# Transformer block: low-rank-adapted attention and top-two expert FFN, Strassen-Winograd products

A Trainium2 kernel in Tile, and a series of changes to it. Each change is traced through the code, then its result is given.

The kernel works on 2048 tokens in two halves of 1024 (`for hf in range(2)`), after a `gen` stage that multiplies weights together into DRAM scratch. Each half runs adapted q, k and v projections, attention, the output projection, and a feed-forward part of seven outer products, each split into two `Quarter` groups. Matrix products use seven multiplications in place of eight: PE fills PSUM banks, ACT and DVE drain them, and Pool makes sums and gathers. Tiles come from tagged slots: `t` has eleven, `w`, `s` and `hw` have two each, and the `x` tags, `sum3` and most others have one. Tile derives every wait, and `manual_schedule` keeps the named engines in code order.

## The inputs

The reference program's inputs, by name, type and shape:

~~~text
x: float32 [32, 64, 1024]
itok_B_0_2: int32 [32]
itok_B_0_7: int32 [32]
L0_cond_W: float32 [1024, 1024]
L0_cond_lora_A: float32 [5, 1024, 32]
L0_cond_lora_B_w: float32 [1024, 32]
L0_attn_w_qkv: float32 [1536, 1024]
L0_attn_b_qkv: float32 [1536]
L0_attn_w_o: float32 [1024, 1024]
L0_attn_b_o: float32 [1024]
L0_cond2_W: float32 [1024, 1024]
L0_cond2_Wr: float32 [8, 1024]
L0_cond2_A: float32 [8, 16, 1024]
L0_cond2_B: float32 [8, 1024, 16]
L0_ffn_W_base: float32 [1024, 1024]
L0_ffn_b_base: float32 [1024]
L0_ffn_W_router: float32 [8, 1024]
L0_ffn_A: float32 [8, 16, 1024]
L0_ffn_B: float32 [8, 1024, 16]
~~~

## The kernel

This version passes the check below. Parts that the changes do not touch are left out, as marked.

~~~python
import math
from contextlib import ExitStack
from functools import partial
import numpy as np
import concourse.bacc as bacc
import concourse.bass as bass
import concourse.tile as tile
from concourse import mybir
from concourse._compat import with_exitstack
from concourse.bass_utils import run_bass_kernel_spmd
F32 = mybir.dt.float32
I32 = mybir.dt.int32
AF = mybir.ActivationFunctionType
ALU = mybir.AluOpType
AX = mybir.AxisListType
P = 128
D = 1024
KC = D // P
B, S = 32, 64
T = B * S
HD, NH, NKV = 32, 32, 8
E, R = 8, 16
NL, LR = 5, 32
TH = T // 2
BH = TH // S
NT = TH // P
NS = TH // 512
BS = 512 // S
WG = 256
NQ = D + 2 * NKV * HD
NF = D + E * R + E
SCALE = 1.0 / math.sqrt(HD)
_C = {}
# ... lines 34 to 48 left out
NCONST = _n
# ... lines 50 to 64 left out
def block_kernel(ctx: ExitStack, tc: tile.TileContext, a, out: bass.AP):
    nc = tc.nc
    PSUM = bass.MemoryType.PSUM
    const = ctx.enter_context(tc.tile_pool(name="const", bufs=1))
    xp = ctx.enter_context(tc.tile_pool(name="xp", bufs=1))
    wp = ctx.enter_context(tc.tile_pool(name="wp", bufs=2))
    scratch = ctx.enter_context(tc.tile_pool(name="scratch", bufs=1, space=bass.MemoryType.DRAM))
    tp = ctx.enter_context(tc.tile_pool(name="tp", bufs=11))
    sm = ctx.enter_context(tc.tile_pool(name="sm", bufs=4))
    psum = ctx.enter_context(tc.tile_pool(name="psum", bufs=5, space=PSUM))
    def ps_tile(name):
        return psum.tile([P, 512], F32, tag="ps", name=name)
    def group_bank(name):
        return psum.tile([P, 512], F32, tag="bank", name=name, bufs=3)
    def tmp(name):
        return tp.tile([P, 512], F32, tag="t", name=name)
    def small(name):
        return sm.tile([P, NT, E], F32, tag="small", name=name, bufs=12)
    late = {}
    cst = const.tile([P, NCONST], F32, tag="consts", name="consts")
# ... lines 85 to 90 left out
    index = const.tile([P, B + B // 2], I32, tag="index", name="index")
    def load_x(hf):
        t = [xp.tile([P, TH], F32, tag=f"x{kc}", name=f"x{kc}_{hf}") for kc in range(KC)]
        for kc in range(KC):
            nc.sync.dma_start(t[kc], a["xT"][kc, :, hf * TH : (hf + 1) * TH])
        return t
# ... lines 97 to 108 left out
    lab = const.tile([P, B], F32, tag="lab", name="lab")
    wrap = const.tile([P, B], F32, tag="wrap", name="wrap")
    rows_of = const.tile([P, B], I32, tag="rows_of", name="rows_of")
    lang = const.tile([P, B // 2], F32, tag="lang", name="lang")
    lbias = const.tile([P, B // 2, E], F32, tag="lbias", name="lbias")
# ... lines 114 to 129 left out
    H = KC // 2
    def by_sequence(m):
        return m.rearrange("p (b t) -> p b t", t=S)
    def weight_sums(w, name, s=None):
        h = w.shape[1] // 2
        a11, a12 = w[:, :h, :P], w[:, h:, :P]
        a21, a22 = w[:, :h, P:], w[:, h:, P:]
        if s is None:
            s = wp.tile([P, 4, h, P], F32, tag="s", name=f"s_{name}")
        nc.gpsimd.tensor_add(s[:, 0], a21, a22)
        nc.gpsimd.tensor_sub(s[:, 1], s[:, 0], a11)
        nc.gpsimd.tensor_sub(s[:, 2], a11, a21)
        nc.gpsimd.tensor_sub(s[:, 3], a12, s[:, 1])
        return s
# ... lines 144 to 155 left out
        def __init__(self, b, n, h, tiles):
            self.b, self.n, self.h, self.tiles = b, n, h, tiles
        def make(self, kc, which=range(4)):
            whole = len(self.b(kc, 0).shape) == 2
            column_sums(
                [t and t[kc] for t in self.tiles],
                lambda i, c: self.b(i * self.h + kc, c),
                lambda t: t[:, : self.n] if whole else by_sequence(t),
                which,
            )
        def __call__(self, j, kc):
            return self.tiles[j][kc][:, : self.n]
    def columns(name, pool, b, n, h=H):
        tiles = [pool.tile([P, h, 512], F32, tag=f"sum{j}", name=f"sum{j}_{name}") for j in range(4)]
        c = Columns(b, n, h, [[t[:, kc, :] for kc in range(h)] for t in tiles])
        c.whole = tiles
        return c
    def all_column_sums(name, pool, b, n):
        t = columns(name, pool, b, n)
        for j in range(4):
            for kc in range(H):
                t.make(kc, (j,))
        return t
    class Group:
        def __init__(self, name, w, s, t, out, extra=None, known=None, bank=group_bank, late=False):
            self.name, self.out, self.extra, self.known, self.late = name, out, extra, known, late
            self.n, self.b, self.new = t.n, t.b, bank
# ... lines 183 to 190 left out
        def right(self, x, kc):
            if x[0] == "t":
                return self.t(int(x[1]) - 1, kc)
            return self.b((int(x[0]) - 1) * self.h + kc, int(x[1]) - 1)
        def bank(self, x):
            return self.new(f"{self.name}_{x}")[:, : self.n]
        def sum(self, x):
            return tmp(f"{self.name}_{x}")[:, : self.n]
        def mult(self, ps, left, right, first=False):
# ... lines 200 to 208 left out
        def more(self, ps, r, c):
            if self.extra is not None:
                for lhs, rhs in self.extra(r, c):
                    nc.tensor.matmul(ps, lhs, rhs, start=False, stop=True, skip_group_check=True)
        def tell(self, r, c, add):
            if self.known is not None:
                self.known(r, c, add)
        def p1(self):
            self.x, self.add10 = self.bank("x"), self.sum("p1")
            self.mult(self.x, "11", "11", True)
            nc.scalar.copy(self.add10, self.x)
            self.tell(1, 0, self.add10)
        def p6(self):
            self.y, self.add01 = self.bank("y"), self.sum("u1")
            self.mult(self.y, "s2", "t2", True)
            nc.vector.tensor_add(self.add01, self.y, self.add10)
            self.tell(0, 1, self.add01)
        def p5(self):
            self.z = self.bank("z")
            self.mult(self.z, "s1", "t1", True)
            if not self.late:
                self.more(self.z, 1, 1)
        def p7(self):
            self.mult(self.y, "s3", "t3")
            self.add11 = self.sum("u2")
            nc.vector.tensor_add(self.add11, self.y, self.add10)
            self.tell(1, 1, self.add11)
        def out11(self):
            self.out(1, 1, self.z, self.add11)
        def p2(self):
            self.mult(self.x, "12", "21")
            if not self.late:
                self.out00()
        def out00(self):
            self.more(self.x, 0, 0)
            self.out(0, 0, self.x, None)
        def p3(self):
            self.mult(self.z, "s4", "22")
            self.more(self.z, 0, 1)
            self.out(0, 1, self.z, self.add01)
        def p4(self):
            self.mult(self.y, "22", "t4")
            if not self.late:
                self.out10()
        def out10(self):
            self.more(self.y, 1, 0)
            self.out(1, 0, self.y, self.add10)
        MAIN = ("p1", "p6", "p5", "p7", "out11", "p2", "p3", "p4")
        EARLY = ("p1", "p2", "p6", "p5", "p7", "out11", "p4", "p3")
        def main(self):
            for step in self.MAIN:
                getattr(self, step)()
        def early(self):
            for step in self.EARLY:
                getattr(self, step)()
    class Quarter(Group):
        def sum(self, x):
            if x != "u1":
                self.pair = tmp(f"{self.name}_{x}")
            at = self.n if x == "u1" else 0
            return self.pair[:, at : at + self.n]
        def begin(self):
            self.p1()
            self.p6()
        def middle(self):
            for step in (self.p5, self.p2, self.p7, self.out11):
                step()
        def end(self):
            self.p4()
            self.p3()
    SEVEN = (
# ... lines 280 to 282 left out
    PRIOR = {"p6": "a", "p2": "a", "p7": "b", "p3": "b", "p4": "c"}
    KEPT = {"p1": "a", "p6": "b", "p7": "c", "p5": "z"}
    OUT = {"p2": (0, 0), "p3": (0, 1), "p4": (1, 0), "p5": (1, 1)}
    class RankGroup(Group):
        def __init__(self, name, w, s, t, out, rank, z_bank=group_bank):
            super().__init__(name, w, s, t, out, late=True)
            self.rank, self.z_bank = rank, z_bank
        def rows(self, ps, r, c, at):
            lhs, rhs = self.rank(r, c, slice(at * LR, (at + 1) * LR))
            nc.tensor.matmul(ps, lhs, rhs, start=False, stop=True, skip_group_check=True)
        def p5(self):
            self.z = self.z_bank(f"{self.name}_z")[:, : self.n]
            self.mult(self.z, "s1", "t1", True)
        def last_rows(self):
            self.rows(self.z, 0, 1, 3)
        def out01(self):
            self.out(0, 1, self.z, self.add01)
# ... lines 300 to 308 left out
        def p4(self):
            self.mult(self.y, "22", "t4")
            self.out(1, 0, self.y, self.add10)
        def p3(self):
            self.mult(self.z, "s4", "22")
        def main(self, begun=0, held=None):
            steps = (
                *(self.p1, self.p6, self.p5, self.p7, self.p2),
                *(lambda: self.together(held), self.p4, self.p3),
            )
            for step in steps[begun:]:
                step()
    def load_w(from_, name):
        w = wp.tile([P, KC, WG], F32, tag="w", name=f"w_{name}")
        nc.sync.dma_start(w, from_)
        return w
    hp = ctx.enter_context(tc.tile_pool(name="hp", bufs=2))
    def gather(to, at):
        nc.gpsimd.indirect_dma_start(
            to, None, a["a1"], bass.IndirectOffsetOnAxis(ap=rows_of[:, at : at + 1], axis=0)
        )
    def gathered(s, new, n):
        tiles = []
        for b0 in range(0, BS, n):
            t = new(f"a1_0_{s}_{b0}")
            for b in range(n):
                gather(t[:, b, :], s * BS + b0 + b)
            tiles.append(t)
        return tiles
    def ranks(hf, s, x, tiles, low):
        n = BS // len(tiles)
        ps = ps_tile(f"h_{hf}_{s}")
        rows = tmp(f"rows_{hf}_{s}")
        def half(i):
            for b in range(BS):
                for g in range(4):
                    kc = i * 4 + g
                    nc.tensor.matmul(
                        ps[g * LR : (g + 1) * LR, b * S : (b + 1) * S],
                        tiles[b // n][:, b % n, kc * LR : (kc + 1) * LR],
                        x[kc][:, (s * BS + b) * S : (s * BS + b + 1) * S],
                        start=(i, b) == (0, 0),
                        stop=i == 1,
                        skip_group_check=True,
                    )
            if i == 1:
                nc.scalar.mul(rows, ps, 0.5)
        def stacked():
            ps = ps_tile(f"low_{hf}_{s}")
            nc.tensor.matmul(ps, stack, rows, start=True, stop=True)
            nc.scalar.copy(low[:, s * 512 : (s + 1) * 512], ps)
        return lambda: half(0), lambda: half(1), stacked
    def new_low(hf):
        return hp.tile([P, TH], F32, tag="hw", name=f"low_{hf}")
    later = []
    def done_later():
        while later:
            later.pop(0)()
    cqkv = scratch.tile([P, KC, NQ], F32, tag="cqkv", name="cqkv")
    cffn = scratch.tile([P, KC, NF], F32, tag="cffn", name="cffn")
    cf7 = scratch.tile([P, 7, 8, 2, 2, P], F32, tag="cf7", name="cf7")
    FACTORS = ("s1", "s2", "11", "21", "12", "22", "s3", "s4")
    b1q = const.tile([P, NQ], F32, tag="b1q", name="b1q")
    b1d = const.tile([P, 5, P], F32, tag="b1d", name="b1d")
    b2s = scratch.tile([P, NF], F32, tag="b2s", name="b2s")
    wos = scratch.tile([P, 8, 4, 2, P], F32, tag="wos", name="wos")
    def differences(dst, src, n):
        v = src[:, : n * 2 * P].rearrange("p (g r o) -> p g r o", r=2, o=P)
        nc.gpsimd.tensor_sub(dst, v[:, :, 0, :], v[:, :, 1, :])
    with tc.tile_pool(name="gen", bufs=1) as gen:
        def low_rows(name, low, right, n, dst, rows=None):
            for at in range(0, n, 512):
                m = min(512, n - at)
# ... lines 382 to 389 left out
                nc.scalar.dma_start(dst[:, at : at + m], rows[:, :m])
        def rank_rows(name, low, right, n, dst):
            banks = {at: ps_tile(f"{name}_{at}") for at in range(0, n, 512)}
            def stacked(at, rows):
                ps = ps_tile(f"{name}s_{at}")
                nc.tensor.matmul(ps, stack, rows, start=True, stop=True)
                nc.scalar.copy(dst[:, at : at + 512], ps)
            def half(i):
                for at, ps in banks.items():
                    for g in range(4):
# ... lines 400 to 404 left out
                    if i == 1:
                        rows = tmp(f"{name}o_{at}")
                        nc.scalar.copy(rows, ps)
                        later.append(lambda at=at, rows=rows: stacked(at, rows))
            return lambda: half(0), lambda: half(1)
        def halves(right, n):
            return lambda kc, c: right[:, kc, c * n // 2 : (c + 1) * n // 2]
        def sums_of(name, right, n):
            t = Columns(halves(right, n), n // 2, H, [None] * 4)
            def make(*which):
                for j in which:
                    s = gen.tile([P, H, 512], F32, tag=f"sum{j}", name=f"sum{j}_{name}")
                    t.tiles[j] = [s[:, kc, :] for kc in range(H)]
                    for kc in range(H):
                        t.make(kc, (j,))
# ... lines 420 to 422 left out
        ):
# ... lines 424 to 426 left out
            def load(g):
                while len(ws) <= min(g, 3):
                    ws.append(load_w(a[inner][which[len(ws)]], f"{name}{len(ws)}"))
            def out(g, r, c, ps, add):
                o = tmp(f"{name}{g}{r}{c}")[:, :h] if kept is None else kept(g, r, c)
                if add is None:
                    nc.scalar.copy(o, ps)
                else:
                    nc.vector.tensor_add(o, ps, add)
                if diagonal and r == c:
                    d = o[:, which[g] * P : (which[g] + 1) * P]
                    nc.vector.tensor_add(d, d, ident)
                if kept is None:
                    nc.scalar.dma_start(dst[:, g + r * H, at + c * h : at + (c + 1) * h], o)
            done = list(order) if order is not None else [(0, step) for step in Group.EARLY]
            done += [(g, step) for g in range(done[-1][0] + 1, 4) for step in Group.MAIN]
            for g, step in done:
                if g not in groups:
                    load(g + 1)
                    s = weight_sums(ws[g], f"{name}{g}")
# ... lines 447 to 450 left out
        wq = gen.tile([P, KC, D], F32, tag="right", name="wq")
        wkv = gen.tile([P, KC, NQ - D], F32, tag="wkv", name="wkv")
        w3 = gen.tile([P, KC, D], F32, tag="right", name="w3")
        w3x = gen.tile([P, KC, NF - D], F32, tag="w3x", name="w3x")
        b1 = gen.tile([P, KC, LR], F32, tag="b1", name="b1")
        w0, w1 = (wp.tile([P, KC, WG], F32, tag="w", name=f"w_cq{g}") for g in range(2))
        first_half, second_half = slice(0, H), slice(H, KC)
        outs = [slice(r * P, (r + 1) * P) for r in range(2)]
        nc.sync.dma_start(w0[:, first_half, outs[0]], a["w1"][0, :, first_half, outs[0]])
        for c in range(2):
            cols = slice(c * D // 2, (c + 1) * D // 2)
# ... lines 462 to 465 left out
        nc.sync.dma_start(w1[:, first_half], a["w1"][1, :, first_half])
        nc.sync.dma_start(w0[:, first_half, outs[1]], a["w1"][0, :, first_half, outs[1]])
        nc.sync.dma_start(w0[:, second_half], a["w1"][0, :, second_half])
        for kc in range(H, KC):
# ... lines 470 to 481 left out
        def gather_first(s):
            tags = iter(("w_os", "s_os"))
            first_pass[s] = gathered(
                s, lambda name: gen.tile([P, 4, KC * LR], F32, tag=next(tags), name=name), 4
            )
        def load_first(w):
            b1q_rows[1]()
            first_pass["x"], first_pass["low"] = load_x(0), new_low(0)
        def first_ranks(s):
            *halves_of_ranks, stacked = ranks(0, s, first_pass["x"], first_pass[s], first_pass["low"])
            for step in halves_of_ranks:
                step()
            later.append(stacked)
            if s == 0:
                gather_first(1)
        def after_first_sum(w):
            done_later()
            for kc in range(H):
                t_cq.make(kc, (3,))
            labels_and_languages()
            gather_first(0)
        def load_kv(w):
            nc.sync.dma_start(wkv, a["wqkv"][:, :, D:])
            done_later()
# ... lines 506 to 526 left out
        def load_w3(w):
            nc.sync.dma_start(w3, a["w3"][:, :, :D])
            nc.sync.dma_start(w3x, a["w3"][:, :, D:])
# ... lines 530 to 540 left out
        b2 = hp.tile([P, TH], F32, tag="hw", name="b2").rearrange("p (k o) -> p k o", o=P)
        nc.sync.dma_start(b2, a["b2"])
        def narrow(g, w):
            for r in range(2):
                ps = ps_tile(f"cx{g}{r}")
                for kc in range(KC):
# ... lines 547 to 549 left out
                    )
                o = tmp(f"cx{g}{r}")[:, : NF - D]
                nc.scalar.copy(o, ps[:, : NF - D])
                nc.scalar.dma_start(cffn[:, (0, 2, 1, 3)[g] + r * H, D:], o)
        def wo_sums(*ns):
            for n in ns:
                wo = gen.tile([P, H, WG], F32, tag="w_os", name=f"w_os{n}")
                nc.sync.dma_start(wo, a["wo"][n % 4, :, n // 4 * H : (n // 4 + 1) * H, :])
                s = gen.tile([P, 4, 2, P], F32, tag="s_os", name=f"s_os{n}")
                weight_sums(wo, None, s)
                nc.gpsimd.dma_start(wos[:, n], s)
        cf = gen.tile([P, 2, 2, 2, 512], F32, tag="wkv", name="cf")
        at_of = {left: n for n, (_, left, _) in enumerate(SEVEN)}
        def block_of(left):
            r, k = int(left[0]) - 1, int(left[1]) - 1
            return [cf[:, i, k, r, :] for i in range(2)]
        sums_of_cf = {}
        def level_one(kappa, j, x, y, op):
            s = [tmp(f"cfs{kappa}{j}{i}") for i in range(2)]
            for i in range(2):
                op(s[i], x[i], y[i])
            sums_of_cf[j] = s
        def level_two(kappa, left, x):
            def pairs(v):
                return v.rearrange("p (s o) -> p s o", s=2)
            a11, a21, a12, a22 = (pairs(v)[:, i] for v in x for i in range(2))
            s, t = (tmp(f"cft{kappa}{left}{i}") for i in range(2))
            s1, s2, s3, s4 = (pairs(v)[:, i] for v in (s, t) for i in range(2))
            nc.vector.tensor_add(s1, a21, a22)
# ... lines 579 to 606 left out
        def first_w(w):
            narrow(2, w)
            first_pass["w4"] = load_w(cqkv[:, :, 4 * WG : 5 * WG], "qk04")
# ... lines 610 to 631 left out
        b2f_rows = gen.tile([P, 2, 512], F32, tag="w3x", name="b2f_rows")
        for half in range(2):
            at = slice(half * 512, (half + 1) * 512)
            low_rows(f"b2f{half}", b2, w3[:, :, at], 512, b2s[:, at], b2f_rows[:, half])
        first_pass["w0"] = load_w(cqkv[:, :, :WG], "qk00")
    late["logits"] = const.tile([P, KC, 32], F32, tag="wr", name="wr")
    nc.sync.dma_start(late["logits"], a["wr2"])
    in_order.close()
    def load_late():
        nc.sync.dma_start(late["logits"][:, :, E : 2 * E], cffn[:, :, NF - E :])
    def gates_of(n, hf, lgv, more):
        nm = f"r{n}_{hf}"
        def wide(v):
            return v.unsqueeze(2).to_broadcast([P, NT, E])
        def one(name):
            return sm.tile([P, NT], F32, tag="one", name=f"{name}{nm}", bufs=10)
# ... lines 648 to 662 left out
        l2 = small(f"l2{nm}")
        nc.vector.scalar_tensor_tensor(l2, oh1, -3e38, l1, ALU.mult, ALU.add)
        m2, oh2 = first_max(l2, 2)
        e = one("e")
        nc.vector.tensor_sub(e, m2, m1)
        nc.scalar.activation(e, e, AF.Exp)
        g1 = one("g1")
        nc.vector.tensor_scalar(g1, e, 0.5, 0.5, ALU.mult, ALU.add)
        nc.vector.reciprocal(g1, g1)
        g2 = one("g2")
# ... lines 673 to 676 left out
        gates = late["pool"].tile([P, NT, E, R], F32, tag="gates", name=f"gates{nm}")
        nc.gpsimd.tensor_copy(gates, oh1.unsqueeze(3).to_broadcast([P, NT, E, R]))
        return gates
    def gates_turned(n, hf, gates):
        nm, turned = f"r{n}_{hf}", []
        for s in range(NS):
            gp = ps_tile(f"gp{nm}_{s}")
            for i in range(4):
                nc.tensor.transpose(
                    gp[:, i * P : (i + 1) * P],
                    gates[:, s * 4 + i, :, :].rearrange("p e r -> p (e r)"),
                    ident,
                )
            gs = tmp(f"gs{nm}_{s}")
            nc.scalar.copy(gs, gp)
            turned.append(gs)
        return turned
    def scaled(n, hf, h, gs):
        nm = f"r{n}_{hf}"
        both = hp.tile([P, TH], F32, tag="hw", name=f"hw{nm}")
        hw = [both[:, s * 512 : (s + 1) * 512] for s in range(NS)]
        for s in range(NS):
            nc.vector.tensor_mul(hw[s], h[s], gs[s])
        return hw
    def scoped(name, bufs=1, side="left"):
        return pools.enter_context(tc.tile_pool(name=name, bufs=bufs, side=side, reuse_waits="tile"))
    def new_q(hf):
        return scoped(f"q{hf}").tile([P, 2, BH, 4, S], F32, tag="q", name=f"q_{hf}")
    for hf in range(2):
        x = first_pass["x"] if hf == 0 else load_x(hf)
        def x_half(kc, c, x=x):
            return x[kc].rearrange("p (b c t) -> p b c t", c=2, t=S)[:, :, c, :]
        if hf == 0:
            pools = ExitStack()
            q = new_q(0)
        else:
            pools, q = next_pools, next_q
        act = scoped(f"act{hf}")
        ep = scoped(f"e{hf}", 8)
        attention, pools = pools, ExitStack()
        xt = all_column_sums(f"x{hf}", scoped(f"sums_x{hf}"), x_half, 512)
        if hf == 0:
            low = first_pass["low"]
        else:
            low = new_low(hf)
            a1 = q[:, 1].rearrange("p b m t -> p b (m t)")
            tiles = [a1[:, s * BS : (s + 1) * BS] for s in range(NS)]
            steps = [ranks(hf, s, x, tiles[s : s + 1], low) for s in range(NS)]
            first_halves, second_halves, sums = zip(*steps)
        def low_half(c, low=low):
            return low.rearrange("p (b c t) -> p b c t", c=2, t=S)[:, :, c, :]
        k = act.tile([P, 2, BH, S], F32, tag="k", name=f"k_{hf}")
        v = act.tile([P, NT, NKV * HD], F32, tag="v", name=f"v_{hf}")
        def rope(oc, s, raw):
            bs = slice(s, BH, 2)
            dst = q[:, oc // 4, bs, oc % 4, :] if oc < KC else k[:, oc - KC, bs, :]
            c3 = cos.unsqueeze(1).to_broadcast([P, BS, S])
            s3 = sin.unsqueeze(1).to_broadcast([P, BS, S])
            t2 = tmp(f"t2_{hf}_{oc}_{s}")
            rv, t2v = by_sequence(raw), by_sequence(t2)
            nc.vector.stream_shuffle(t2, raw, [i ^ 1 for i in range(32)])
            nc.gpsimd.tensor_mul(rv, rv, c3)
            nc.vector.tensor_mul(t2v, t2v, s3)
            rotated()
            unfinished.append((dst, rv, t2v))
        unfinished = []
        def rotated():
            while unfinished:
                nc.vector.tensor_add(*unfinished.pop())
        def qk_pair(g, z_bank=group_bank):
            w = first_pass.pop(f"w{g}", None)
            if w is None:
                w = load_w(cqkv[:, :, g * WG : (g + 1) * WG], f"qk{hf}{g}")
            def out(r, c, ps, add):
                oc = 2 * g + r
                raw = tmp(f"raw_{hf}_{oc}_{c}")
                bias = bqk[:, oc : oc + 1]
                if add is None:
                    nc.scalar.activation(raw, ps, AF.Identity, bias=bias)
                else:
                    nc.vector.scalar_tensor_tensor(raw, ps, bias, add, ALU.add, ALU.add)
                rope(oc, c, raw)
            def rank(r, c, rows):
                b = b1d[rows, g, :] if (r, c) == (0, 1) else b1q[rows, (2 * g + r) * P : (2 * g + r + 1) * P]
                return b, low_half(c)[rows]
            return RankGroup(f"qk{hf}{g}", w, weight_sums(w, f"qk{hf}{g}"), xt, out, rank, z_bank)
        begun = {}
        def v_ranks(*ts):
            for at, t in enumerate(ts):
                begun[t] = group_bank(f"v_{hf}_{t}")[:, :WG]
                rows = slice(at * LR, (at + 1) * LR)
                nc.tensor.matmul(
                    begun[t],
                    low[rows, t * P : (t + 1) * P],
                    b1q[rows, 5 * WG :],
                    start=True,
# ... lines 773 to 785 left out
        def v_out(t):
            nc.vector.tensor_add(v[:, t, :], begun.pop(t), bv)
# ... lines 788 to 803 left out
        def per_key(v):
            return v.rearrange("p (n t) -> p n t", t=S)
        def wide(v):
            return v.unsqueeze(2).to_broadcast([P, 8, S])
        def masked(u, sc=None, js=range(4)):
            sc = sc or scores(u)
            for j in js:
                e = ep.tile([P, 512], F32, tag="e", name=f"e_{hf}_{u}_{j}")
# ... lines 812 to 815 left out
        def maxima(u, js=range(4)):
            for j in js:
                ev = per_key(units[u][j])
                top = sm.tile([P, 8], F32, tag="top", name=f"top_{hf}_{u}_{j}", bufs=6)
                nc.vector.tensor_reduce(top, ev, AX.X, ALU.max)
                nc.gpsimd.tensor_sub(ev, ev, wide(top))
        def normalised(u):
            for e in units[u]:
                nc.scalar.activation(e, e, AF.Exp, scale=SCALE)
            for two in range(2):
                tot = sm.tile([P, 2, 8], F32, tag="tot", name=f"tot_{hf}_{u}_{two}", bufs=4)
                es = [per_key(e) for e in units[u][2 * two : 2 * two + 2]]
                for i in range(2):
                    nc.vector.tensor_reduce(tot[:, i], es[i], AX.X, ALU.add)
                nc.vector.reciprocal(tot, tot)
                for i in range(2):
                    nc.gpsimd.tensor_mul(es[i], es[i], wide(tot[:, i]))
        def turned(u):
            turned = []
            for j, e in enumerate(units.pop(u)):
# ... lines 836 to 838 left out
                ws = wsp.tile([P, 512], F32, tag="ws", name=f"ws_{hf}_{u}_{j}")
# ... lines 840 to 842 left out
        def values(u, turned, bank=ps_tile):
# ... lines 844 to 856 left out
            for b in range(2):
# ... lines 858 to 860 left out
                )
        pair = qk_pair(4)
        if hf == 0:
            pair.p1()
        else:
            with tc.manual_schedule(engines={mybir.EngineType.PE}):
                for do in first_halves:
                    do()
                pair.p1()
                for do in second_halves + (pair.p6,) + sums:
                    do()
        pair.main(1 + hf)
        for g in (0, 1):
            held, pair = pair, qk_pair(g, (ps_tile, group_bank)[g])
            pair.main(held=held)
        pair.last_rows()
        pair.out01()
        if hf == 0:
            load_late()
        def o_columns(G):
            return lambda kc, c: q[:, G, c::2, kc, :]
        def o_load(G, p):
            nm = f"o{hf}{G}{p}"
            w = wp.tile([P, 2, H, WG], F32, tag="w", name=f"w_{nm}")
            s = wp.tile([P, 2, 4, 2, P], F32, tag="s", name=f"s_{nm}")
# ... lines 886 to 889 left out
        def o_sums(G, tiles, u0, u1):
            b0, b1 = 2 * (u0 % 4), 2 * (u1 - 1) % 8 + 2
            def b(i, c, kcs):
                return q[:, G, 2 * b0 + c : 2 * b1 : 2, 2 * i + kcs.start : 2 * i + kcs.stop, :]
            for kcs in [slice(0, 2)] if not isinstance(tiles[0], list) else [slice(0, 1), slice(1, 2)]:
                def cols(t):
                    if isinstance(t, list):
                        return by_sequence(t[kcs.start]).unsqueeze(2)[:, b0:b1]
                    return t.rearrange("p k (b t) -> p b k t", t=S)[:, b0:b1]
                column_sums(tiles, lambda i, c: b(i, c, kcs), cols)
        def o_pairs(G, p, ws, t, banks):
# ... lines 901 to 903 left out
            def group(i):
                g = 2 * p + i
                def known(r, c, add):
                    if last:
                        xo = x_half(g + r * H, c)
                        nc.gpsimd.tensor_add(xo, xo, by_sequence(add))
                def out_o(r, c, ps, add):
                    xo = x_half(g + r * H, c)
                    bias = bo[:, g + r * H : g + r * H + 1]
                    to, more = (xo, xo) if last or add is None else (by_sequence(add), by_sequence(add))
                    if G == 0:
                        nc.vector.scalar_tensor_tensor(to, by_sequence(ps), bias, more, ALU.add, ALU.add)
                    else:
                        nc.vector.tensor_add(to, by_sequence(ps), more)
                    if to is not xo:
                        nc.gpsimd.tensor_add(xo, xo, to)
                return Group(f"{nm}{i}", w[:, i], s[:, i], t, out_o, None, known, banks[i])
            return [group(i) for i in range(2)]
        with tc.manual_schedule():
            rotated()
            pair, held = qk_pair(2), None
            for u in range(2):
                g = pair
                g.p1()
                g.p6()
# ... lines 929 to 939 left out
                if u == 0:
                    held, pair = g, qk_pair(3, ps_tile)
                else:
                    wv = load_w(cqkv[:, :, 5 * WG :], f"v{hf}")
# ... lines 944 to 953 left out
            t0 = [sums.tile([P, 2, 512], F32, tag=f"sum{j}", name=f"sum{j}_o{hf}0") for j in range(4)]
# ... lines 955 to 981 left out
            for u in range(4, 8):
# ... lines 983 to 985 left out
                if u == 7:
                    t1 = [
                        [ep.tile([P, 512], F32, tag="e", name=f"sumo{hf}{j}{kc}") for kc in range(2)]
# ... lines 989 to 1016 left out
            pools.close()
            yp = scoped(f"sums_y{hf}", side="right")
            xt = columns(f"y{hf}", yp, x_half, 512)
            for p in range(2):
                for step in ("p1", "p6", "p5", "p7", "p2", "out11", "p4", "p3"):
                    for o in pairs:
                        getattr(o, step)()
                    if p == 1 and step in ("p5", "out11"):
                        xt.make(("p5", "out11").index(step))
                pairs = o_pairs(1, 1, wo1, ot, (group_bank, ps_tile))
            attention.close()
        gathers = []
        if hf == 0:
# ... lines 1030 to 1032 left out
            for b in range(BH):
                gathers.append(partial(gather, next_q[:, 1, b].rearrange("p m t -> p (m t)"), BH + b))
        late["pool"] = fp = scoped(f"ffn{hf}", side="right")
        b2f = fp.tile([P, NF], F32, tag="b2f", name=f"b2f_{hf}")
        nc.sync.dma_start(b2f, b2s)
        b3 = fp.tile([P, D], F32, tag="b3", name=f"b3_{hf}")
        nc.sync.dma_start(b3, a["b3"])
        bd = fp.tile([P, 2, 10, P], F32, tag="bd", name=f"bd_{hf}")
        for kc in range(2, H):
            xt.make(kc)
        def right_of(right):
            if right[0] == "t":
                t = xt.whole[1 if right == "t4" else int(right[1]) - 1]
                return lambda kc, c: t[:, kc, c * 256 : (c + 1) * 256]
            k, c0 = int(right[0]) - 1, int(right[1]) - 1
            return lambda kc, c: x_half(k * H + kc, c0)[:, c * 4 : c * 4 + 4]
        def inner_columns(n):
            right = SEVEN[n][2]
            s = wp.tile([P, 2, 4, 2, P], F32, tag="s", name=f"s_f{hf}{n}")
# ... lines 1052 to 1067 left out
        def logit_rows(c):
            rows = ps_tile(f"lgrows_{hf}_{c}")
            for kc in range(KC):
                at = kc % 4 * 32
                nc.tensor.matmul(
                    rows[at : at + 32],
                    late["logits"][:, kc, :],
                    x_half(kc, c),
                    start=(kc < 4),
                    stop=(kc >= 4),
                )
            rs = tmp(f"lgs_{hf}_{c}")
            nc.scalar.copy(rs, rows)
            return rs
# ... lines 1082 to 1089 left out
                    stop=True,
                )
        w = wp.tile([P, KC, WG], F32, tag="w", name=f"w_h{hf}")
        nc.sync.dma_start(w[:, :, :P], a["a2"])
        nc.sync.dma_start(w[:, :, P:], cffn[:, :, D : D + P])
        h = {}
        def out_h(r, c, ps, add):
            h[r, c] = tmp(f"h{hf}{r}{c}")
            if add is None:
                nc.scalar.copy(h[r, c], ps)
            else:
                nc.vector.tensor_add(h[r, c], ps, add)
        experts_b = (b2f, b3)
        for i, b in enumerate(experts_b):
            bc = b[:, :D].rearrange("p (o c) -> p o c", c=P)
            nc.gpsimd.tensor_sub(bd[:, i, 0:4], bc[:, 0:4], bc[:, 4:8])
            nc.gpsimd.tensor_sub(bd[:, i, 4:6], bc[:, 0:2], bc[:, 2:4])
            nc.gpsimd.tensor_sub(bd[:, i, 6:8], bc[:, 4:6], bc[:, 6:8])
            nc.gpsimd.tensor_sub(bd[:, i, 8:10], bd[:, i, 4:6], bd[:, i, 6:8])
        hw, acc, ring = {}, {}, []
        def accumulator(x):
            pool, tag = {"a": (yp, "sum3"), "b": (fp, "b"), "z": (yp, "sum2"), "c": (None, None)}[x]
            acc[x] = acc["a"] if x == "c" else pool.tile([P, 4, 512], F32, tag=tag, name=f"{x}_f{hf}")
        def quarter(n, q):
            step, _, _ = SEVEN[n]
            if len(ring) < 2:
                ring.append(wp.tile([P, KC, WG], F32, tag="w", name=f"w_f{hf}{q}"))
            w = ring[q].rearrange("p s (k o) -> p s k o", o=P)
            for part in (slice(0, 3), slice(4, 8)):
                nc.sync.dma_start(
                    w[:, part].rearrange("p s k o -> p (s k) o"),
                    cf7[:, n, part, :, q].rearrange("p s k o -> p (s k) o"),
                )
            prior, kept = acc.get(PRIOR.get(step)), acc.get(KEPT.get(step))
            r, c = OUT.get(step, (None, None))
            outs = {}
            def part(t, m, half):
                return t[:, 2 * q + m, half * 256 : (half + 1) * 256]
            def known(m, half, add):
                if prior is not None:
                    to = part(prior if kept is None else kept, m, half)
                    nc.gpsimd.tensor_add(to, part(prior, m, half), add)
            def out_f(m, half, ps, add):
                if prior is not None:
                    add = part(prior if kept is None or add is None else kept, m, half)
                if kept is not None:
                    if add is None:
                        nc.scalar.copy(part(kept, m, half), ps)
                    else:
                        nc.vector.tensor_add(part(kept, m, half), ps, add)
                    return
                oc = 4 * r + q + 2 * m
                both = m in outs
                if not outs and q:
                    outs["pair"] = fp.tile([P, 2, 512], F32, tag="gates", name=f"o_{hf}_{step}")
                if not both:
                    outs[m] = outs["pair"][:, m] if q else tmp(f"o_{hf}_{oc}_{c}")
                o = outs[m][:, half * 256 : (half + 1) * 256]
                nc.vector.scalar_tensor_tensor(o, ps, bb[:, oc : oc + 1], add, ALU.add, ALU.add)
                if both:
                    nc.scalar.dma_start(out[oc, :, hf, c, :], outs[m])
            def extra(m, half):
                differs = (m, half) == (0, 1)
                for i, b in enumerate(experts_b):
                    if step == "p3":
                        lhs = bd[:, i, 8 + q if differs else q + 2 * m]
                    elif differs:
                        lhs = bd[:, i, 4 + 2 * r + q]
                    else:
                        oc = 4 * r + q + 2 * m
                        lhs = b[:, oc * P : (oc + 1) * P]
                    yield lhs, hw[i][c][:, half * 256 : (half + 1) * 256]
            group = Quarter(
                f"f{hf}{n}{q}",
                {name: w[:, i] for i, name in enumerate(FACTORS)},
                None, ts[n], out_f, extra if step in OUT else None, known, (group_bank, ps_tile)[q],
            )
            group.n_q = n, q
            return group
        def finish(group):
            group.end()
            n, q = group.n_q
            if SEVEN[n][0] == "p5":
                for m in range(2):
                    z, b, oc = (acc[x][:, 2 * q + m] for x in "zb"), None, 4 + q + 2 * m
                    z, b = z
                    nc.gpsimd.tensor_add(b, b, z)
                    o = tmp(f"o_{hf}_{oc}_1")
                    nc.vector.scalar_tensor_tensor(
                        o, z, bb[:, oc : oc + 1], acc["c"][:, 2 * q + m], ALU.add, ALU.add
                    )
                    nc.scalar.dma_start(out[oc, :, hf, 1, :], o)
        with tc.manual_schedule(engines={mybir.EngineType.PE, mybir.EngineType.Pool}):
            rs = [logit_rows(c) for c in range(2)]
            group = Group(f"h{hf}", w, weight_sums(w, f"h{hf}"), xt, out_h)
            group.p1()
            for c in range(2):
                logits(c, rs[c])
            lgv = lg[:, : NT * 2 * E].rearrange("p (t n e) -> p t n e", n=2, e=E)
            lg3 = small(f"lg3_{hf}")
            nc.vector.tensor_copy(lg3, lgv[:, :, 1, :])
            gates2 = gates_of("2", hf, lgv[:, :, 0, :], lbias[:, hf * NT : (hf + 1) * NT, :])
            for step in ("p2", "p6", "p5", "p7", "out11"):
                getattr(group, step)()
            ts[0] = inner_columns(0)
            gs = gates_turned("2", hf, gates2)
            group.p4()
            group.p3()
            hw[0] = scaled("2", hf, [h[0, c] for c in range(2)], gs)
            last = None
            for n in range(7):
                step = SEVEN[n][0]
                if step in KEPT:
                    accumulator(KEPT[step])
# ... lines 1204 to 1207 left out
                for r in range(2):
                    group = quarter(n, r)
                    group.begin()
                    for _ in range((0, 2, 2, 2, 5, 3, 2)[n]):
                        if gathers:
                            gathers.pop(0)()
                    if last is not None:
                        finish(last)
                    group.middle()
                    if r == 0 and n < 6:
                        ts[n + 1] = inner_columns(n + 1)
                    last = group
# ... lines 1220 to 1239 left out
def _paired(w):
    return w.reshape(KC, P, 2, 4, P).transpose(3, 1, 0, 2, 4).reshape(4, P, KC, 2 * P)
def _chunked(w):
    return w.reshape(KC, P, -1).transpose(1, 0, 2)
def _by_member(w):
    s = w.shape[1:]
    return w.reshape(2, 4, 4, HD, *s).swapaxes(1, 2).reshape(-1, *s)
# ... lines 1247 to 1266 left out
):
# ... lines 1268 to 1271 left out
    arrays = {
        "consts": np.concatenate(
            [constants()[:, : _C["biases"].start], bias.reshape(-1, P).T, np.tile(bqkv[D + 256 :], (P, 1))], 1
        ),
        "index": np.concatenate(
            [
                np.tile(n(itok_B_0_2), (P, 1)),
# ... lines 1279 to 1301 left out
    aps = {
        name[3:]: nc.dram_tensor(name, v.shape, mybir.dt.from_np(v.dtype), kind="ExternalInput").ap()
        for name, v in arrays.items()
    }
    out = nc.dram_tensor("outT", (KC, P, 2, 2, 512), F32, kind="ExternalOutput").ap()
    with tile.TileContext(nc) as tc:
        block_kernel(tc, aps, out)
    r = run_bass_kernel_spmd(nc, [arrays], core_ids=[0])
# ... lines 1310 to 1312 left out
~~~

## The check

Each version is built for the chip and then run in the instruction-level simulator with its race detector on. The run must end, and the outputs must be finite and agree with the reference within bounds. A version can fail by a data race (a PSUM bank conflict among them), a semaphore race, a deadlock, NaN or inf, wrong values, a read of memory that it has not written, or a refusal by the build. The simulator fills memory that was never written with NaN and refuses most reads of bytes that still belong to an earlier tile. Tile gives a tile its slot at its first write; tiles of one tag take their slots in the order in which the code first writes them, while other ready work may be reordered; a deadlock over slots is found when the kernel is built.

## Change 1, to the kernel above

~~~diff
--- before.py
+++ after.py
@@ -1140,10 +1140,8 @@
                     return
                 oc = 4 * r + q + 2 * m
                 both = m in outs
-                if not outs and q:
-                    outs["pair"] = fp.tile([P, 2, 512], F32, tag="gates", name=f"o_{hf}_{step}")
                 if not both:
-                    outs[m] = outs["pair"][:, m] if q else tmp(f"o_{hf}_{oc}_{c}")
+                    outs[m] = tmp(f"o_{hf}_{oc}_{c}")
                 o = outs[m][:, half * 256 : (half + 1) * 256]
                 nc.vector.scalar_tensor_tensor(o, ps, bb[:, oc : oc + 1], add, ALU.add, ALU.add)
                 if both:
@@ -1179,7 +1177,7 @@
                         o, z, bb[:, oc : oc + 1], acc["c"][:, 2 * q + m], ALU.add, ALU.add
                     )
                     nc.scalar.dma_start(out[oc, :, hf, 1, :], o)
-        with tc.manual_schedule(engines={mybir.EngineType.PE, mybir.EngineType.Pool}):
+        with tc.manual_schedule(engines={mybir.EngineType.PE}):
             rs = [logit_rows(c) for c in range(2)]
             group = Group(f"h{hf}", w, weight_sums(w, f"h{hf}"), xt, out_h)
             group.p1()
~~~

The change takes the second quarter's output tiles from `tmp` instead of a pair under tag `gates`, and leaves Pool out of the last `manual_schedule`. Two things are to be checked: whether the eleven `t` slots cover `outs[m]` beside the sums that overlapping groups hold, and whether Pool's adds in `known`, left to the scheduler, take an order that the fixed PE order can always wait on.

For p2, p3 and p4 a `Quarter` first-writes four `t` tiles: `pair` at `p1`, which also holds `u1`; `outs[0]` at `out00`; a second `pair` at `p7`; `outs[1]` at `out11`. `end` adds none, since `p4` and `p3` bring (1, 0) and (0, 1), whose `m` is already in `outs`. The next quarter's `begin` writes one `pair` before `finish(last)`, so at most five tiles are in use there. With `h[1, 0]`, `h[1, 1]` and two `gs` tiles that makes nine of eleven. First writes follow code order, so no later quarter takes a slot out of turn.

A Pool add in `known` reads `add`, written earlier in the code by ACT or DVE, and `part(prior, m, half)`; `out_f` uses the result further down. Only ready work is moved, so an add taken early waits on nothing unplaced. PE stays in code order and waits only for earlier lines. The first unfinished instruction in code order therefore has its producers and slot complete, and no circle can form.

Verdict: it passes the check.

Result: the version passed the check.

## Change 2, to the kernel above

~~~diff
--- before.py
+++ after.py
@@ -718,7 +718,6 @@
         if hf == 0:
             low = first_pass["low"]
         else:
-            low = new_low(hf)
             a1 = q[:, 1].rearrange("p b m t -> p b (m t)")
             tiles = [a1[:, s * BS : (s + 1) * BS] for s in range(NS)]
             steps = [ranks(hf, s, x, tiles[s : s + 1], low) for s in range(NS)]
~~~

The change drops `new_low(hf)` for the second half, so that `low` still names the first half's tile there. Two things are to be checked: whether the two `hw` slots of `hp` suffice for both `scaled` results of the first half while `low_0` has accesses to come, and whether every first-half read of `low` precedes the second half's copies in `stacked`.

`new_low` and `scaled` both take tag `hw` of `hp`, which has `bufs=2`. Without the removed line, `low` still names the first half's tile; the second half's `stacked` writes it and `rank` reads it through `low_half`. So `low_0` keeps one slot until then, and the first `scaled` result takes the other. `extra` yields `hw[0]` and `hw[1]` in turn to an ordered PE, so `hw[0]` cannot end before `hw[1]` is written. That write finds both slots held.

`last_rows` reads `low` into a bank that `p5` begins from a weight. `first_pass` gave `w4` and `w0` to the first half, so the second half calls `load_w`, tag `w`, two slots. Both are `ring` tiles, reused for all seven steps. In an output quarter `p5` runs `more` ahead of `p7`, `p4` and `p3`, which still read `ring`.

The copies in `stacked` are ordered behind the earlier reads of the same tile. But `hw[1]` waits for `low_0`, `low_0` for `load_w`, `load_w` for `ring`, and `ring` for `hw[1]`.

Verdict: it deadlocks.

Result: the version deadlocked.

~~~text
DeadlockException: Deadlock detected!
Tile x4_1_4142 (needed by I-4150, InstDMACopy from kernel.py::95) is waiting for a slot of tag 'x4' of pool 'xp' (bufs=1); all of that tag's slots are held by x4_0_205.
Tile x5_1_4143 (needed by I-4151, InstDMACopy from kernel.py::95) is waiting for a slot of tag 'x5' of pool 'xp' (bufs=1); all of that tag's slots are held by x5_0_206.
Tile x6_1_4144 (needed by I-4152, InstDMACopy from kernel.py::95) is waiting for a slot of tag 'x6' of pool 'xp' (bufs=1); all of that tag's slots are held by x6_0_207.
Tile x7_1_4145 (needed by I-4153, InstDMACopy from kernel.py::95) is waiting for a slot of tag 'x7' of pool 'xp' (bufs=1); all of that tag's slots are held by x7_0_208.
[cut]
~~~

## Change 3, to the kernel above

~~~diff
--- before.py
+++ after.py
@@ -718,7 +718,6 @@
         if hf == 0:
             low = first_pass["low"]
         else:
-            low = new_low(hf)
             a1 = q[:, 1].rearrange("p b m t -> p b (m t)")
             tiles = [a1[:, s * BS : (s + 1) * BS] for s in range(NS)]
             steps = [ranks(hf, s, x, tiles[s : s + 1], low) for s in range(NS)]
@@ -1108,8 +1107,8 @@
             nc.gpsimd.tensor_sub(bd[:, i, 8:10], bd[:, i, 4:6], bd[:, i, 6:8])
         hw, acc, ring = {}, {}, []
         def accumulator(x):
-            pool, tag = {"a": (yp, "sum3"), "b": (fp, "b"), "z": (yp, "sum2"), "c": (None, None)}[x]
-            acc[x] = acc["a"] if x == "c" else pool.tile([P, 4, 512], F32, tag=tag, name=f"{x}_f{hf}")
+            pool, tag = {"a": (yp, "sum3"), "b": (fp, "b"), "c": (yp, "sum3"), "z": (yp, "sum2")}[x]
+            acc[x] = pool.tile([P, 4, 512], F32, tag=tag, name=f"{x}_f{hf}")
         def quarter(n, q):
             step, _, _ = SEVEN[n]
             if len(ring) < 2:
~~~

The change keeps the first half's `low` for the second half and gives accumulator `c` a tile of its own under tag `sum3`. Two things are to be checked: whether the first write of `acc["c"]` waits only on reads of `acc["a"]` that can finish without it, and whether the two `hw` slots of `hp` serve both `scaled` results alongside a longer-lived `low_0`.

`acc["c"]` now takes the one `sum3` slot of `yp` at the first Pool add of step p7. In the kernel it was the same tile as `acc["a"]`, so the steps using that tile (p1, p6, p2) all precede p7. Their Pool adds stand in `begin` and `middle`, ahead on Pool; what `finish` still touches goes through ACT or DVE after PE's `end`. None needs `acc["c"]`, so this wait can finish.

Tag `hw` of `hp` has two slots. The second half reuses `low`: `stacked` copies into it and `rank` reads it, so `low_0` stays held through the first half's FFN. The first `scaled` result holds the other slot, and `extra` interleaves its reads with those of `hw[1]` on the ordered PE. The multiply for `hw[1]` therefore needs `low_0` gone.

Those late reads of `low`, as in `last_rows`, add to banks begun with `load_w` weights. Both `w` slots belong to `ring` until the seventh step's products. PE stops before these, at the first `more` reading `hw[1]`, and each side waits for the other.

Verdict: it deadlocks.

Result: the version deadlocked.

~~~text
DeadlockException: Deadlock detected!
Tile x4_1_4143 (needed by I-4151, InstDMACopy from kernel.py::95) is waiting for a slot of tag 'x4' of pool 'xp' (bufs=1); all of that tag's slots are held by x4_0_205.
Tile x5_1_4144 (needed by I-4152, InstDMACopy from kernel.py::95) is waiting for a slot of tag 'x5' of pool 'xp' (bufs=1); all of that tag's slots are held by x5_0_206.
Tile x6_1_4145 (needed by I-4153, InstDMACopy from kernel.py::95) is waiting for a slot of tag 'x6' of pool 'xp' (bufs=1); all of that tag's slots are held by x6_0_207.
Tile x7_1_4146 (needed by I-4154, InstDMACopy from kernel.py::95) is waiting for a slot of tag 'x7' of pool 'xp' (bufs=1); all of that tag's slots are held by x7_0_208.
[cut]
~~~

## Change 4, to the kernel above

~~~diff
--- before.py
+++ after.py
@@ -1108,8 +1108,8 @@
             nc.gpsimd.tensor_sub(bd[:, i, 8:10], bd[:, i, 4:6], bd[:, i, 6:8])
         hw, acc, ring = {}, {}, []
         def accumulator(x):
-            pool, tag = {"a": (yp, "sum3"), "b": (fp, "b"), "z": (yp, "sum2"), "c": (None, None)}[x]
-            acc[x] = acc["a"] if x == "c" else pool.tile([P, 4, 512], F32, tag=tag, name=f"{x}_f{hf}")
+            pool, tag = {"a": (yp, "sum3"), "b": (fp, "b"), "c": (yp, "sum3"), "z": (yp, "sum2")}[x]
+            acc[x] = pool.tile([P, 4, 512], F32, tag=tag, name=f"{x}_f{hf}")
         def quarter(n, q):
             step, _, _ = SEVEN[n]
             if len(ring) < 2:
@@ -1128,7 +1128,7 @@
             def known(m, half, add):
                 if prior is not None:
                     to = part(prior if kept is None else kept, m, half)
-                    nc.gpsimd.tensor_add(to, part(prior, m, half), add)
+                    late["sum"] = nc.gpsimd.tensor_add(to, part(prior, m, half), add)
             def out_f(m, half, ps, add):
                 if prior is not None:
                     add = part(prior if kept is None or add is None else kept, m, half)
~~~

The change gives accumulator `c` a tile of its own under tag `sum3` instead of sharing `acc["a"]`, and stores the add in `known` as `late["sum"]`. Two things are to be checked: whether the reads of `acc["a"]` in `finish(last)` can complete while Pool waits to write `acc["c"]`, and whether `known` and `out_f` write every part of `acc["c"]` before it is read.

The first write of `acc["c"]` is the Pool add in `known` at `p1` of step p7. `yp` has one `sum3` slot, so it waits for every access of `acc["a"]`. In the kernel both names meant one tile, so the steps using `acc["a"]` (p1, p6, p2) precede p7. Their Pool adds stand in `begin` and `middle`, ahead on Pool. `finish(last)` leaves `p4` and `p3`: PE products of earlier-made `ts` and `ring`, then `out_f` reads on DVE. PE comes to them after the new quarter's `p1` and `p6`, which use the other bank tag: three banks for `group_bank`, five for `ps_tile`. None of this needs the waiting add, so the slot comes free.

For p7, `prior` is `acc["b"]` and `kept` is `acc["c"]`. `known` writes (1, 0), (0, 1) and (1, 1) before `out_f` adds `ps` to them. (0, 0) arrives with `add` None, so DVE writes `ps` plus the `acc["b"]` part. Over `q` 0 and 1, eight parts of 256 fill 4 × 512. Storing `late["sum"]` leaves the add unchanged.

Verdict: it passes the check.

Result: the version passed the check.

## Change 5, on top of change 1

~~~diff
--- before.py
+++ after.py
@@ -1177,7 +1177,7 @@
                         o, z, bb[:, oc : oc + 1], acc["c"][:, 2 * q + m], ALU.add, ALU.add
                     )
                     nc.scalar.dma_start(out[oc, :, hf, 1, :], o)
-        with tc.manual_schedule(engines={mybir.EngineType.PE}):
+        with tc.manual_schedule(engines={mybir.EngineType.PE, mybir.EngineType.Pool}):
             rs = [logit_rows(c) for c in range(2)]
             group = Group(f"h{hf}", w, weight_sums(w, f"h{hf}"), xt, out_h)
             group.p1()
~~~

The change puts Pool back beside PE in the last `manual_schedule`, while all output tiles in `out_f` still come from `tmp`. Two things are to be checked: whether Pool, in code order through `known` and `gathers`, never waits on work that needs a later Pool instruction, and whether the eleven `t` slots cover `outs[m]` and the overlapping groups' sums under that order.

Per quarter, Pool's code order is the `known` adds of `p1` and `p6`, up to four gathers, any add of `finish(last)`, the `known` add of `p7`, and once, after the first quarter's `middle`, the copy in `gates_of`. Each add waits for an ACT copy or DVE add whose PE product stands earlier. The gathers fill `next_q`, which becomes `q` of the second half, from other columns of `rows_of`, the tile that `gather_first` already read in the `gen` stage. `inner_columns(n + 1)` takes one of two `s` slots; step n-1's tile had its last products in the `finish(last)` just above. So every wait points to an earlier line.

The two `pair` tiles of a quarter are read by Pool at `p1`, `p6` and `p7`, none of them in `end`. After `middle`, a p2, p3 or p4 quarter still needs its two `outs` tiles but neither `pair`, since `out_f` takes `add` from `prior`; the next `begin` adds one `pair`, making three. After `finish`, the new quarter reaches four itself. Adding `h[1, 0]`, `h[1, 1]` and two `gs` tiles gives eight of eleven, and Pool's reads of a `pair` all stand before the next quarter's `begin`.

Verdict: it passes the check.

Result: the version passed the check.
